# A change to a kernel

A Trainium2 kernel in Tile. Each change is traced through the code before it is run; then its result is given, and at the end why.

## The inputs

From the reference program:

~~~python
kernel_name = 'mk_recurrent_d1_jaxref_r4_dee1c3'
_drawn_inputs = setup_inputs
def setup_inputs(seed: int=0):
    np.random.seed(seed)
    _w = jnp.asarray
    def _L0_attn_setup():
        import jax, jax.numpy as jnp
        import numpy as np
        B, S, H = (4, 512, 512)
        key = jax.random.key(seed)
        k1, k2, k3 = jax.random.split(key, 3)
        xav_qkv = float(np.sqrt(6.0 / (H + 3 * H)))
        xav_out = float(np.sqrt(6.0 / (H + H)))
        return {'hidden_states': jax.random.normal(k1, (B, S, H), dtype=jnp.float32), 'w_qkv': jax.random.uniform(k2, (3 * H, H), minval=-xav_qkv, maxval=xav_qkv, dtype=jnp.float32), 'b_qkv': jnp.zeros((3 * H,), dtype=jnp.float32), 'w_out': jax.random.uniform(k3, (H, H), minval=-xav_out, maxval=xav_out, dtype=jnp.float32), 'b_out': jnp.zeros((H,), dtype=jnp.float32)}
    _L0_attn_in = _L0_attn_setup()
    def _L0_ffn_setup():
        import jax, jax.numpy as jnp
        import numpy as np
        TOP_K = 2
        EPS = 1e-06
        key = jax.random.key(seed)
        ks = jax.random.split(key, 5)
        B, S, D, E = (4, 512, 512, 8)
        sd = 1.0 / np.sqrt(D)
        return {'x': jax.random.normal(ks[0], (B, S, D), jnp.float32), 'router_w': jax.random.normal(ks[1], (D, E), jnp.float32) * sd, 'router_b': jnp.zeros((E,), jnp.float32), 'expert_w': jax.random.normal(ks[2], (E, D, D), jnp.float32) * sd, 'expert_b': jnp.zeros((E, D), jnp.float32), 'proj_w': jax.random.normal(ks[3], (D, D), jnp.float32) * sd, 'proj_b': jnp.zeros((D,), jnp.float32), 'norm_w': jnp.ones((D,), jnp.float32)}
    _L0_ffn_in = _L0_ffn_setup()
    _d = {'L0_attn_hidden_states': _L0_attn_in['hidden_states'], 'L0_attn_w_qkv': _L0_attn_in['w_qkv'], 'L0_attn_b_qkv': _L0_attn_in['b_qkv'], 'L0_attn_w_out': _L0_attn_in['w_out'], 'L0_attn_b_out': _L0_attn_in['b_out'], 'L0_ffn_router_w': _L0_ffn_in['router_w'], 'L0_ffn_router_b': _L0_ffn_in['router_b'], 'L0_ffn_expert_w': _L0_ffn_in['expert_w'], 'L0_ffn_expert_b': _L0_ffn_in['expert_b'], 'L0_ffn_proj_w': _L0_ffn_in['proj_w'], 'L0_ffn_proj_b': _L0_ffn_in['proj_b'], 'L0_ffn_norm_w': _L0_ffn_in['norm_w']}
    _x0 = _d['L0_attn_hidden_states']
    _d['L0_attn_hidden_states'] = jax.random.normal(jax.random.fold_in(jax.random.key(seed), 1), (2, 1024, 512), dtype=_x0.dtype)
    del _x0
    return _d
def setup_inputs(seed=0):
    import zlib
    import numpy as np
    out = dict(_drawn_inputs(seed))
    spreads = {'L0_attn_b_qkv': (0.0, 0.1),
     'L0_attn_b_out': (0.0, 0.1),
     'L0_ffn_router_b': (0.0, 0.446),
     'L0_ffn_expert_b': (0.0, 0.8),
     'L0_ffn_proj_b': (0.0, 0.387),
     'L0_ffn_norm_w': (1.0, 0.2)}
    factors = {}
    for name, (base, spread) in spreads.items():
        noise = np.random.default_rng([zlib.crc32(name.encode()), seed]).standard_normal(out[name].shape)
        drawn = base * np.exp(spread * noise) if base else spread * noise
        out[name] = jnp.asarray(drawn.astype(out[name].dtype))
    for name, factor in factors.items():
        out[name] = (out[name] * factor).astype(out[name].dtype)
    return out
~~~

## The kernel

This version passes the check below.

~~~python
import math
from contextlib import ExitStack
import concourse.bass as bass
import concourse.tile as tile
from concourse import mybir
from concourse.bass import ds, ts
from concourse.masks import make_identity
from concourse._compat import with_exitstack
FP = mybir.dt.float32
BF = mybir.dt.bfloat16
I32 = mybir.dt.int32
AF = mybir.ActivationFunctionType
ALU = mybir.AluOpType
AX = mybir.AxisListType
ENG = mybir.EngineType
PSUM = bass.MemoryType.PSUM
DRAM = bass.MemoryType.DRAM
P = 128
LN_EPS = 1e-5
RMS_EPS = 1e-6
LOWEST = -3.0e38
@with_exitstack
def kernel_body(
    ctx: ExitStack,
    tc: tile.TileContext,
    hidden: bass.AP,
    w_qkvT: bass.AP,
    b_qkv: bass.AP,
    w_outT: bass.AP,
    b_out: bass.AP,
    router_w: bass.AP,
    router_b: bass.AP,
    expert_w: bass.AP,
    expert_b: bass.AP,
    proj_w: bass.AP,
    proj_b: bass.AP,
    norm_w: bass.AP,
    out: bass.AP,
):
    nc = tc.nc
    B, S, H = hidden.shape
    E = router_w.shape[1]
    KC = H // P
    NTOK = B * S
    NT = NTOK // P
    ST = S // P
    G = 4
    SH = S // 512
    NS = 2 * NT + E - 1
    NSP = NS + 1
    scale = 1.0 / math.sqrt(H)
    x_d = hidden.rearrange("b (t p) h -> p (b t) h", p=P)
    out_d = out.rearrange("b (t p) h -> p (b t) h", p=P)
    const = ctx.enter_context(tc.tile_pool(name="const", bufs=1))
    keep = ctx.enter_context(tc.tile_pool(name="keep", bufs=1))
    dram = ctx.enter_context(tc.tile_pool(name="dram", bufs=1, space=DRAM))
    ps_big = ctx.enter_context(tc.tile_pool(name="ps_big", bufs=2, space=PSUM))
    ps_mm = ctx.enter_context(tc.tile_pool(name="ps_mm", bufs=4, space=PSUM))
    def pool(name, bufs=1, side="left"):
        guard = tc.tile_pool(name=name, bufs=bufs, side=side, reuse_waits="tile")
        return guard, guard.__enter__()
    def close(guard):
        guard.__exit__(None, None, None)
    free = set()
    def traced():
        return nc.cur_bb.bb.instructions
    def keep_order():
        last = {}
        for ins in traced():
            if ins.name in free:
                continue
            if ins.engine in last:
                tc.add_manual_dep(
                    ins,
                    last[ins.engine],
                    mybir.DependencyInfo(
                        mybir.DependencyClass.NoSync, mybir.DependencyReason.DATA
                    ),
                    reason="written order",
                )
            last[ins.engine] = ins.name
    pe, dve, act, gps, sp = nc.tensor, nc.vector, nc.scalar, nc.gpsimd, nc.sync
    QP = P // 4
    def put(d, rows):
        sp.dma_start(d.rearrange("q p f -> p q f"), rows.rearrange("p (q f) -> p q f", q=4))
    def take(z, d):
        sp.dma_start(z.rearrange("p i f -> p (i f)"), d.rearrange("q (a i) f -> (q a) (i f)", i=4))
    def turn(dst, z, order="(a i)"):
        dve.transpose(
            dst.rearrange(f"p j {order} -> p i j a", a=QP),
            z.rearrange("p i (j b) -> p i j b", b=QP),
        )
    def spread(eng, z, rows):
        for q in range(4):
            eng.dma_start(
                z[ts(q, QP)], rows[:, ts(q, P)].rearrange("(i a) f -> a i f", a=QP)
            )
    def turn_w(dst, z):
        for r in range(KC):
            dve.transpose(
                dst[:, :, ts(r, P)].rearrange("p j (i a) -> p i j a", a=QP),
                z[:, ts(r, 4), :].rearrange("p i (j b) -> p i j b", b=QP),
            )
    def in_turn(a):
        return a.rearrange("p (q j b) -> p j q b", q=4, b=QP)
    def own(a):
        return a.rearrange("p (j q b) -> p j q b", q=4, b=QP)
    xnT = [keep.tile([P, KC, S], FP, tag=f"xnT{b}", name=f"xnT{b}") for b in range(B)]
    vo = [keep.tile([P, ST, H], FP, tag=f"vo{b}", name=f"vo{b}") for b in range(B)]
    wqk = keep.tile([P, KC, H], FP, name="wqk")
    PW = 2 * P
    NPB = ST // 2
    qT = keep.tile([P, NPB, KC, PW], FP, name="qT")
    wqkT = qT.rearrange("p k c f -> p (k c f)").rearrange("p (n f) -> p n f", f=H)
    xn_d = dram.tile([NTOK, H], FP, name="xn_d")
    ho_d = dram.tile([NS * P, H], FP, name="ho_d")
    raw_guard, raw = pool("raw", side="right")
    ln_guard, ln = pool("ln")
    E1 = E + 1
    HH = H // 2
    rwvo = ln.tile([P, KC, H + E1], FP, name="rwvo")
    rw = rwvo[:, :, HH : HH + E1]
    halves = ((0, HH), (HH + E1, HH))
    x = {}
    def load_x(t):
        x[t] = ln.tile([P, H], FP, tag="x", name=f"x{t}", bufs=8)
        sp.dma_start(x[t], x_d[:, t, :])
    wv_in = raw.tile([P, KC, H], FP, name="wv_in")
    wZ = [raw.tile([P, H // QP, P], FP, tag=f"wZ{i}", name=f"wZ{i}") for i in range(2)]
    wo = raw.tile([P, KC, H], FP, name="wo")
    bqkv = const.tile([P, 3, KC], FP, name="bqkv")
    bqk = const.tile([P, 2, KC], FP, name="bqk")
    def load_wv(c):
        sp.dma_start(wv_in[:, c, :], w_qkvT[ts(c, P), ts(2, H)])
    def load_wo(n):
        sp.dma_start(
            wo[:, :, ts(n, HH)], w_outT[:, ts(n, HH)].rearrange("(c p) h -> p c h", p=P)
        )
    act.dma_start(bqkv, b_qkv.rearrange("p (i c) -> p i c", i=3))
    act.dma_start(rw[:, :, 0:E], router_w.rearrange("(c p) e -> p c e", p=P))
    load_wv(0)
    load_wo(0)
    for c in range(1, KC):
        load_wv(c)
    for t in range(2):
        load_x(t)
    load_wo(1)
    spread(sp, wZ[0], w_qkvT[:, ts(0, H)])
    for t in range(2, 8):
        load_x(t)
    ident = const.tile([P, P], FP, name="ident")
    make_identity(nc, ident)
    for q in range(4):
        for j in range(KC):
            gps.tensor_copy(bqk[ts(q, QP), :, j], bqkv[ts(j, QP), 0:2, q])
    ln_eps = const.tile([P, 1], FP, name="ln_eps")
    gps.memset(ln_eps, LN_EPS)
    rms_eps = const.tile([P, 1], FP, name="rms_eps")
    gps.memset(rms_eps, RMS_EPS)
    order = const.tile([P, E], FP, name="order")
    for e in range(E):
        gps.memset(order[:, e : e + 1], float(E - e))
    ones = const.tile([P, P], FP, name="ones")
    gps.memset(ones, 1.0)
    rb = const.tile([P, E1], FP, name="rb")
    gps.dma_start(rb[:, 0:E], router_b.partition_broadcast(P))
    bo = const.tile([P, H], FP, name="bo")
    mv = const.tile([P, NT, 2], FP, name="mv")
    std = const.tile([P, NT], FP, name="std")
    rstd = const.tile([P, NT], FP, name="rstd")
    shift = const.tile([P, NT], FP, name="shift")
    lg1 = const.tile([P, NT, E1], FP, name="lg1")
    lg = lg1[:, :, 0:E]
    ssq = const.tile([P, NT], FP, name="ssq")
    rms = const.tile([P, NT], FP, name="rms")
    rrms = const.tile([P, NT], FP, name="rrms")
    u = const.tile([P, KC], FP, name="u")
    csc = const.tile([P, NT], FP, name="csc")
    wp = const.tile([P, 2, 2, NT], FP, name="wp")
    wgt, pos = wp[:, 0], wp[:, 1]
    tok = const.tile([P, NSP], I32, name="tok")
    wgt_m = const.tile([P, 2, NT], FP, name="wgt_m")
    posi_m = const.tile([P, 2, NT], I32, name="posi_m")
    esl = const.tile([P, NSP], I32, name="esl")
    upper = const.tile([P, P], FP, name="upper")
    gps.memset(upper, 1.0)
    gps.affine_select(
        out=upper, in_=upper, pattern=[[1, P]], base=0, channel_multiplier=-1,
        compare_op=ALU.is_gt, fill=0.0,
    )
    iota = const.tile([P, P], FP, name="iota")
    gps.iota(
        iota, [[1, P]], base=0, channel_multiplier=0, allow_small_or_imprecise_dtypes=True
    )
    mixed = const.tile([P, QP, 4], FP, name="mixed")
    gps.iota(
        mixed, [[1, QP], [QP, 4]], base=0, channel_multiplier=0,
        allow_small_or_imprecise_dtypes=True,
    )
    number = const.tile([P, 1], FP, name="number")
    gps.iota(
        number, [[0, 1]], base=0, channel_multiplier=1, allow_small_or_imprecise_dtypes=True
    )
    mix = const.tile([P, P], FP, name="mix")
    gps.tensor_scalar(mix, mixed.rearrange("p a i -> p (a i)"), number, None, ALU.is_equal)
    tpart = const.tile([P, 2, NT, 2], FP, name="tpart")
    gps.iota(
        tpart[:, :, :, 0], [[0, 2], [1, NT]], base=0, channel_multiplier=0,
        allow_small_or_imprecise_dtypes=True,
    )
    gps.iota(
        tpart[:, :, :, 1], [[0, 2], [0, NT]], base=0, channel_multiplier=1,
        allow_small_or_imprecise_dtypes=True,
    )
    carry = const.tile([P, E, NT], FP, name="carry")
    gps.memset(carry, 1.0)
    gps.memset(carry[:, :, 0:1], 0.0)
    def weighted(w_, bias, name):
        s_ = raw.tile([P, H], FP, tag="s", name=name, bufs=3)
        for c in range(KC):
            b_ = bias[:, c : c + 1]
            if c:
                dve.scalar_tensor_tensor(s_, w_[:, c, :], b_, s_, ALU.mult, ALU.add)
            else:
                dve.tensor_scalar(s_, w_[:, c, :], b_, None, ALU.mult)
        return s_
    def columns(s_, name):
        ps = ps_mm.tile([P, 512], FP, tag="mm", name=name)
        for c in range(KC):
            pe.matmul(
                ps[:, c : c + 1], lhsT=s_[:, ts(c, P)], rhs=ones[:, 0:1], start=True, stop=True
            )
        return ps[:, 0:KC]
    DIRECT = 4
    def norm(g):
        gs = ts(g, 2)
        two = (2 * g, 2 * g + 1)
        for t in two:
            st = ln.tile([P, 6], FP, tag="bnst", name=f"bnst{t}", bufs=4)
            dve.bn_stats(st, x[t])
            dve.bn_aggr(mv[:, t, :], st)
        act.activation(
            std[:, gs], mv[:, gs, 1:2].rearrange("p t o -> p (t o)"), AF.Sqrt, bias=ln_eps
        )
        dve.reciprocal(rstd[:, gs], std[:, gs])
        dve.scalar_tensor_tensor(
            shift[:, gs], mv[:, gs, 0:1].rearrange("p t o -> p (t o)"), -1.0, rstd[:, gs],
            ALU.mult, ALU.mult,
        )
        for t in two:
            scaled = dict(bias=shift[:, t : t + 1], scale=rstd[:, t : t + 1])
            if t < DIRECT:
                xw[t] = raw.tile([P, H], FP, tag="xw", name=f"xw{t}", bufs=DIRECT)
                act.activation(xw[t], x[t], AF.Identity, **scaled)
            xn_[t] = ln.tile([P, H], FP, tag="xn", name=f"xn{t}", bufs=5)
            act.activation(in_turn(xn_[t]), own(x[t]), AF.Identity, **scaled)
        if two[0] >= DIRECT:
            for t in two:
                xs[t] = dram.tile([4, P, P], FP, tag="xn_s", name=f"xn_s{t}", bufs=6)
                put(xs[t], xn_[t])
        for t in two:
            if t + 8 < NT:
                load_x(t + 8)
        for t in two:
            sp.dma_start(xn_d[ts(t, P), :], xn_[t])
        if two[0] >= DIRECT:
            for t in two:
                xz[t] = ln.tile([P, 4, P], FP, tag="xz", name=f"xz{t}", bufs=6)
                take(xz[t], xs.pop(t))
    xs, xz, xn_, xw = {}, {}, {}, {}
    def turn_x(t):
        dst = xnT[t // ST][:, :, ts(t % ST, P)]
        if t >= DIRECT:
            turn(dst, xz.pop(t))
            return
        ps = ps_mm.tile([P, 512], FP, tag="mm", name=f"xt{t}").rearrange(
            "p (j f) -> p j f", j=KC
        )
        for j in range(KC):
            pe.transpose(ps[:, j, :], xw[t][:, ts(j, P)], ident)
        dve.tensor_copy(dst, ps)
    wvT = {}
    def turn_wv(c):
        ps = ps_mm.tile([P, 512], FP, tag="mm", name=f"wvt{c}").rearrange(
            "p (o f) -> p o f", o=KC
        )
        for oc in range(KC):
            pe.transpose(ps[:, oc, :], wv_in[:, c, ts(oc, P)], ident)
        wvT[c] = raw.tile([P, KC, P], FP, name=f"wvT{c}")
        dve.tensor_copy(wvT[c], ps)
    def product_vo(n, hc):
        at_, size = halves[n]
        ps = ps_mm.tile([P, 512], FP, tag="mm", name=f"pvo{hc}_{n}")
        for c in range(KC):
            pe.matmul(
                ps[:, :size],
                lhsT=wvT[hc][:, c, :],
                rhs=wo[:, c, ts(n, HH)],
                start=(c == 0),
                stop=(c == KC - 1),
            )
        act.copy(rwvo[:, hc, at_ : at_ + size], ps[:, :size])
    turn_wv(0)
    turn_wv(1)
    for hc in range(KC):
        product_vo(0, hc)
        if hc + 2 < KC:
            turn_wv(hc + 2)
        if hc == 2:
            norm(0)
    turn_w(wqkT[:, 0:KC], wZ[0])
    product_vo(1, 0)
    norm(1)
    bb = raw.tile([P, KC], FP, name="bb")
    dve.tensor_tensor(bb, bqkv[:, 0, :], bqkv[:, 1, :], ALU.mult)
    product_vo(1, 1)
    sq_ = weighted(wqkT[:, 0:KC], bqk[:, 1], "sq")
    product_vo(1, 2)
    norm(2)
    product_vo(1, 3)
    pbb = ps_mm.tile([P, 512], FP, tag="mm", name="pbb")
    pe.matmul(pbb[:, 0:KC], lhsT=ones, rhs=bb, start=True, stop=True)
    dve.tensor_reduce(rb[:, E:E1], pbb[:, 0:KC], AX.X, ALU.add)
    turn_x(0)
    turn_x(1)
    dve.tensor_copy(rw[:, :, E], columns(sq_, "pw"))
    for t in range(NT):
        if t % 2 == 0 and t + 6 < NT:
            norm(t // 2 + 3)
        if t + 2 < NT:
            turn_x(t + 2)
        pv = ps_big.tile([P, 2, 512], FP, tag="big", name=f"pv{t}")
        for n, cols in enumerate((ds(0, HH + E1), ds(HH + E1, HH))):
            for c in range(KC):
                pe.matmul(
                    pv[:, n, : HH + E1 * (1 - n)],
                    lhsT=xnT[t // ST][:, c, ts(t % ST, P)],
                    rhs=rwvo[:, c, cols],
                    start=(c == 0),
                    stop=(c == KC - 1),
                )
        dst = vo[t // ST][:, t % ST, :].rearrange("p (n f) -> p n f", n=2)
        act.copy(dst, pv[:, :, 0:HH])
        dve.tensor_tensor(lg1[:, t, :], pv[:, 0, HH : HH + E1], rb, ALU.add)
        if t == 1:
            spread(sp, wZ[1], w_qkvT[:, ts(1, H)])
        if t == 2:
            gps.dma_start(bo, b_out.partition_broadcast(P))
        if t == 4:
            turn_w(wqkT[:, KC:], wZ[1])
        if t == 6:
            sk_ = weighted(wqkT[:, KC:], bqk[:, 0], "sk")
        if t == 8:
            vb = weighted(wo, bqkv[:, 2], "vb")
        if t == 9:
            dve.tensor_copy(u, columns(sk_, "pu"))
        if t == 11:
            pvb = ps_mm.tile([P, 512], FP, tag="mm", name="pvb")
            pe.matmul(pvb, lhsT=ones, rhs=vb, start=True, stop=True)
            dve.tensor_tensor(bo, pvb, bo, ALU.add)
            close(raw_guard)
            ew_guard, ewp = pool("ew", side="right")
            ew = ewp.tile([P, E, KC, H], FP, name="ew")
        if t == 12:
            for e in range(E):
                sp.dma_start(ew[:, e], expert_w[e].rearrange("(c p) f -> p c f", p=P))
    close(ln_guard)
    eb_guard, ebp = pool("eb", side="right")
    eb = ebp.tile([P, E, H], FP, name="eb")
    sp.dma_start(eb, expert_b.partition_broadcast(P))
    def queries(oc):
        ps = ps_big.tile([P, SH, 512], FP, tag="big", name=f"pq{oc}")
        for half in range(SH):
            for c in range(KC):
                pe.matmul(
                    ps[:, half, :],
                    lhsT=wqk[:, c, ts(oc, P)],
                    rhs=xnT[0][:, c, ts(half, 512)],
                    start=(c == 0),
                    stop=(c == KC - 1),
                )
        act.activation(
            qT[:, :, oc, :],
            ps.rearrange("p a (k f) -> p (a k) f", f=PW),
            AF.Identity,
            bias=u[:, oc : oc + 1],
        )
    def queries_of(k):
        for oc in range(KC):
            ps = ps_mm.tile([P, 512], FP, tag="mm", name=f"pr{k}_{oc}")
            for c in range(KC):
                pe.matmul(
                    ps[:, :PW],
                    lhsT=wqk[:, c, ts(oc, P)],
                    rhs=xnT[1][:, c, ts(k, PW)],
                    start=(c == 0),
                    stop=(c == KC - 1),
                )
            act.activation(qT[:, k, oc, :], ps[:, :PW], AF.Identity, bias=u[:, oc : oc + 1])
    def product(hc):
        ps = ps_mm.tile([P, 512], FP, tag="mm", name=f"pqk{hc}")
        for c in range(KC):
            pe.matmul(
                ps,
                lhsT=wqkT[:, c, ts(hc, P)],
                rhs=wqkT[:, KC + c, :],
                start=(c == 0),
                stop=(c == KC - 1),
            )
        act.copy(wqk[:, hc, :], ps)
    rt_guard, rt = pool("rt")
    def bc(a):
        return a.unsqueeze(2).to_broadcast([P, NT, E])
    hot = rt.tile([P, 2, NT, E], FP, name="hot")
    def first_max(src, n):
        m = rt.tile([P, NT], FP, name=f"m{n}")
        dve.tensor_reduce(m, src, AX.X, ALU.max)
        key = rt.tile([P, NT, E], FP, name=f"key{n}")
        dve.tensor_tensor(key, src, bc(m), ALU.is_equal)
        dve.tensor_tensor(
            key, key, order.unsqueeze(1).to_broadcast([P, NT, E]), ALU.mult
        )
        km = rt.tile([P, NT], FP, name=f"km{n}")
        dve.tensor_reduce(km, key, AX.X, ALU.max)
        dve.tensor_tensor(hot[:, n], key, bc(km), ALU.is_equal)
        return m
    m1 = first_max(lg, 0)
    rest = rt.tile([P, NT, E], FP, name="rest")
    dve.scalar_tensor_tensor(rest, hot[:, 0], LOWEST, lg, ALU.mult, ALU.add)
    m2 = first_max(rest, 1)
    ex = rt.tile([P, NT], FP, name="ex")
    dve.tensor_tensor(ex, m2, m1, ALU.subtract)
    act.activation(ex, ex, AF.Exp)
    both = rt.tile([P, E, NT], FP, name="both")
    dve.tensor_tensor(both.rearrange("p e t -> p t e"), hot[:, 0], hot[:, 1], ALU.add)
    upto = rt.tile([P, E, NT], FP, name="upto")
    def flat(a):
        return a.rearrange("p a b -> p (a b)")
    dve.tensor_tensor_scan(flat(upto), flat(carry), flat(both), 0.0, ALU.mult, ALU.add)
    before = rt.tile([P, E, NT], FP, name="before")
    dve.tensor_tensor(before, upto, both, ALU.subtract)
    product(0)
    product(1)
    pk = ps_mm.tile([P, 512], FP, tag="mm", name="pk")
    pe.matmul(pk[:, 0:E], lhsT=ones, rhs=upto[:, :, NT - 1], start=True, stop=True)
    pr_ = ps_mm.tile([P, 512], FP, tag="mm", name="prank")
    pe.matmul(pr_[:, : E * NT], lhsT=upper, rhs=flat(both), start=True, stop=False)
    pe.matmul(pr_[:, : E * NT], lhsT=ones, rhs=flat(before), start=False, stop=True)
    cnt = rt.tile([P, E], I32, name="cnt")
    dve.tensor_scalar(cnt, pk[:, 0:E], float(P - 1), None, ALU.add)
    dve.tensor_scalar(cnt, cnt, 7, None, ALU.logical_shift_right)
    nsl = rt.tile([P, E], FP, name="nsl")
    dve.tensor_copy(nsl, cnt)
    end = rt.tile([P, E], FP, name="end")
    dve.tensor_tensor_scan(end, ones[:, 0:E], nsl, 0.0, ALU.mult, ALU.add)
    first = rt.tile([P, E], FP, name="first")
    dve.tensor_tensor(first, end, nsl, ALU.subtract)
    dve.tensor_scalar(first, first, float(P), None, ALU.mult)
    row = rt.tile([P, E, NT], FP, name="row")
    dve.tensor_tensor(
        row,
        pr_[:, : E * NT].rearrange("p (e t) -> p e t", e=E),
        first.unsqueeze(2).to_broadcast([P, E, NT]),
        ALU.add,
    )
    for n in range(2):
        dve.tensor_tensor(
            hot[:, n], hot[:, n], row.rearrange("p e t -> p t e"), ALU.mult
        )
    dve.tensor_reduce(pos, hot, AX.X, ALU.add)
    loi = rt.tile([P, 2, NT], I32, name="loi")
    dve.tensor_copy(loi, pos)
    dve.tensor_scalar(loi, loi, P - 1, None, ALU.bitwise_and)
    lo = rt.tile([P, 2, NT], FP, name="lo")
    dve.tensor_copy(lo, loi)
    hi = rt.tile([P, 2, NT], FP, name="hi")
    dve.tensor_tensor(hi, pos, lo, ALU.subtract)
    dve.tensor_scalar(hi, hi, 1.0 / P, None, ALU.mult)
    tsel = rt.tile([P, 2 * NT, 2, NSP], BF, name="tsel")
    hsel = rt.tile([P, 2 * NT, NSP], BF, name="hsel")
    dve.tensor_tensor(
        hsel,
        iota[:, 0:NSP].unsqueeze(1).to_broadcast([P, 2 * NT, NSP]),
        flat(hi).unsqueeze(2).to_broadcast([P, 2 * NT, NSP]),
        ALU.is_equal,
    )
    tp = tpart.rearrange("p n t k -> p (n t) k")
    for k in range(2):
        dve.tensor_tensor(
            tsel[:, :, k, :],
            hsel,
            tp[:, :, k].unsqueeze(2).to_broadcast([P, 2 * NT, NSP]),
            ALU.mult,
        )
    product(2)
    product(3)
    queries(0)
    pt_ = ps_mm.tile([P, 512], FP, tag="mm", name="ptok")
    LG = 8
    for g in range(2 * NT // LG):
        lsel = rt.tile([P, LG, P], BF, tag="lsel", name=f"lsel{g}", bufs=4)
        dve.tensor_tensor(
            lsel,
            mixed.rearrange("p a i -> p (a i)").unsqueeze(1).to_broadcast([P, LG, P]),
            flat(lo)[:, ts(g, LG)].unsqueeze(2).to_broadcast([P, LG, P]),
            ALU.is_equal,
        )
        for j in range(LG):
            i = g * LG + j
            pe.matmul(
                pt_[:, : 2 * NSP],
                lhsT=lsel[:, j, :],
                rhs=tsel[:, i].rearrange("p k s -> p (k s)"),
                start=(i == 0),
                stop=(i == 2 * NT - 1),
            )
    tk = rt.tile([P, 2, NSP], FP, name="tk")
    dve.tensor_copy(tk.rearrange("p k s -> p (k s)"), pt_[:, : 2 * NSP])
    dve.scalar_tensor_tensor(
        tok, tk[:, 0, :], float(P), tk[:, 1, :], ALU.mult, ALU.add
    )
    past = rt.tile([P, NSP, E], FP, name="past")
    dve.tensor_tensor(
        past,
        iota[:, 0:NSP].unsqueeze(2).to_broadcast([P, NSP, E]),
        end.unsqueeze(1).to_broadcast([P, NSP, E]),
        ALU.is_ge,
    )
    npast = rt.tile([P, NSP], FP, name="npast")
    dve.tensor_reduce(npast, past, AX.X, ALU.add)
    dve.tensor_scalar(esl, npast, float(E - 1), None, ALU.min)
    den2 = rt.tile([P, NT], FP, name="den2")
    dve.tensor_scalar(den2, ex, 1.0, None, ALU.add)
    dve.reciprocal(wgt[:, 0], den2)
    dve.tensor_tensor(wgt[:, 1], ex, wgt[:, 0], ALU.mult)
    dve.tensor_scalar(csc, lg1[:, :, E], scale, None, ALU.mult)
    close(rt_guard)
    queries(1)
    pm = ps_mm.tile([P, 512], FP, tag="mm", name="pm")
    pe.matmul(
        pm[:, : 4 * NT], lhsT=mix, rhs=wp.rearrange("p k n t -> p (k n t)"), start=True, stop=True
    )
    pm_ = pm[:, : 4 * NT].rearrange("p (k n t) -> p k n t", k=2, n=2)
    dve.tensor_copy(wgt_m, pm_[:, 0])
    dve.tensor_copy(posi_m, pm_[:, 1])
    for oc in range(2, KC):
        queries(oc)
    pw_guard, pwp = pool("pw")
    pw = pwp.tile([P, KC, H], FP, name="pw")
    mo_guard, mo = pool("mo", bufs=3)
    LR = 8
    regs, xg, xs, sz, gT = {}, {}, {}, {}, {}
    def expert_of(s):
        if s % LR == 0:
            n = min(LR, NS - s)
            was = len(traced())
            _, got = nc.values_load_multi_w_load_instructions(
                esl[0:1, s : s + n],
                engines=(ENG.PE, ENG.DVE),
                min_val=0,
                max_val=E - 1,
                skip_runtime_bounds_check_because="a count of comparisons, held below E",
            )
            regs.update({s + i: r for i, r in enumerate(got)})
            free.update(ins.name for ins in traced()[was:])
        return regs.pop(s)
    def gather(s):
        xg[s] = mo.tile([P, H], FP, tag="xg", name=f"xg{s}")
        gps.indirect_dma_start(
            out=xg[s],
            out_offset=None,
            in_=xn_d,
            in_offset=bass.IndirectOffsetOnAxis(ap=tok[:, s : s + 1], axis=0),
        )
    def put_s(s):
        xs[s] = dram.tile([4, P, P], FP, tag="xs", name=f"xs{s}", bufs=4)
        put(xs[s], xg.pop(s))
    def take_s(s):
        sz[s] = mo.tile([P, 4, P], FP, tag="sz", name=f"sz{s}")
        take(sz[s], xs.pop(s))
    def turn_s(s):
        gT[s] = mo.tile([P, KC, P], FP, tag="gT", name=f"gT{s}", bufs=2)
        turn(gT[s], sz.pop(s), "(i a)")
    def expert(s):
        r = expert_of(s)
        ph = ps_mm.tile([P, 512], FP, tag="mm", name=f"ph{s}")
        g_ = gT.pop(s)
        for c in range(KC):
            pe.matmul(
                ph,
                lhsT=g_[:, c, :],
                rhs=ew[:, ds(r, 1), c, :].rearrange("p e f -> p (e f)"),
                start=(c == 0),
                stop=(c == KC - 1),
            )
        h = mo.tile([P, H], FP, tag="h", name=f"h{s}")
        dve.tensor_tensor(
            h, ph, eb[:, ds(r, 1), :].rearrange("p e f -> p (e f)"), ALU.add
        )
        act.activation(h, h, AF.Silu)
        act.dma_start(ho_d[ts(s, P), :], h)
    steps = ((gather, 4), (put_s, 3), (take_s, 2), (turn_s, 1), (expert, 0))
    def pipeline(steps, i, n):
        for step, lead in steps:
            if 0 <= i + lead < n:
                step(i + lead)
    for s in range(-steps[0][1], NS):
        pipeline(steps, s, NS)
        if s == LR:
            for q in range(4):
                sp.dma_start(
                    pw[ts(q, QP)], proj_w[ts(q, P), :].rearrange("(j b) f -> b j f", b=QP)
                )
    close(mo_guard)
    close(eb_guard)
    close(ew_guard)
    KH = KC // 2
    NP = NT // 2
    at_guard, at = pool("at", bufs=2)
    cm_guard, cm = pool("cm", bufs=2)
    pb = cm.tile([P, H], FP, name="pb", bufs=1)
    nw = cm.tile([P, H], FP, name="nw", bufs=1)
    hg, cs, cz, ct, xr, y = {}, {}, {}, {}, {}, {}
    ps_, pz, pT, den, rden, base = {}, {}, {}, {}, {}, {}
    sw, tw = {}, {}
    def left(k):
        a_ = qT[:, k % NPB]
        return [a_[:, ds(h * KH, KH), ts(i, P)] for i in range(2) for h in range(2)]
    def right(b):
        return [xnT[b][:, ds(h * KH, KH), ts(n, 512)] for h in range(2) for n in range(2)]
    def sum_left(k):
        a11, a12, a21, a22 = left(k)
        w_ = at.tile([P, 3, KH, P], FP, tag="sw", name=f"sw{k}")
        s2, s3, s4 = (w_[:, i] for i in range(3))
        gps.tensor_tensor(s3, a11, a21, ALU.subtract)
        gps.tensor_tensor(a21, a21, a22, ALU.add)
        gps.tensor_tensor(s2, a21, a11, ALU.subtract)
        gps.tensor_tensor(s4, a12, s2, ALU.subtract)
        sw[k] = a21, s2, s3, s4
    def sum_right(b):
        b11, b12, b21, b22 = right(b)
        w_ = at.tile([P, 3, KH, 512], FP, tag="tw", name=f"tw{b}", bufs=1)
        t2, t3, t4 = (w_[:, i] for i in range(3))
        dve.tensor_tensor(t3, b22, b12, ALU.subtract)
        dve.tensor_tensor(b12, b12, b11, ALU.subtract)
        dve.tensor_tensor(t2, b22, b12, ALU.subtract)
        dve.tensor_tensor(t4, b21, t2, ALU.subtract)
        tw[b] = b12, t2, t3, t4
    def fetch(t):
        hg[t] = []
        for n in range(2):
            g_ = cm.tile([P, H], FP, tag=f"hg{n}", name=f"hg{n}_{t}")
            gps.indirect_dma_start(
                out=g_,
                out_offset=None,
                in_=ho_d,
                in_offset=bass.IndirectOffsetOnAxis(ap=posi_m[:, n, t : t + 1], axis=0),
            )
            hg[t].append(g_)
    def combine(t):
        a_, b_ = hg.pop(t)
        act.activation(a_, a_, AF.Copy, scale=wgt_m[:, 0, t : t + 1])
        cb = cm.tile([P, H], FP, tag="cb", name=f"cb{t}")
        dve.scalar_tensor_tensor(cb, b_, wgt_m[:, 1, t : t + 1], a_, ALU.mult, ALU.add)
        cs[t] = dram.tile([4, P, P], FP, tag="cs", name=f"cs{t}", bufs=4)
        put(cs[t], cb)
    def take_c(t):
        cz[t] = cm.tile([P, 4, P], FP, tag="cz", name=f"cz{t}")
        take(cz[t], cs.pop(t))
        xr[t] = cm.tile([P, H], FP, tag="xr", name=f"xr{t}")
        sp.dma_start(xr[t], xn_d[ts(t, P), :])
    def turn_c(t):
        ct[t] = cm.tile([P, KC, P], FP, tag="ct", name=f"ct{t}")
        turn(ct[t], cz.pop(t), "(i a)")
        gps.tensor_tensor(in_turn(xr[t]), in_turn(xr[t]), own(pb), ALU.add)
    def project(t):
        po = ps_mm.tile([P, 512], FP, tag="mm", name=f"po{t}")
        c_ = ct.pop(t)
        for c in range(KC):
            pe.matmul(
                po, lhsT=c_[:, c, :], rhs=pw[:, c, :], start=(c == 0), stop=(c == KC - 1)
            )
        y[t] = cm.tile([P, H], FP, tag="y", name=f"y{t}", bufs=4)
        dve.tensor_tensor(own(y[t]), own(po), in_turn(xr.pop(t)), ALU.add)
        act.activation(po, y[t], AF.Square, accum_out=ssq[:, t : t + 1])
    def gates(ts_):
        g_ = ds(ts_[0], len(ts_))
        act.activation(rms[:, g_], ssq[:, g_], AF.Sqrt, bias=rms_eps, scale=1.0 / H)
        dve.reciprocal(rrms[:, g_], rms[:, g_])
        for t in ts_:
            base[t] = cm.tile([P, H], FP, tag="base", name=f"base{t}", bufs=4)
            sp.dma_start(base[t], x_d[:, t, :])
            dve.scalar_tensor_tensor(y[t], y[t], rrms[:, t : t + 1], nw, ALU.mult, ALU.mult)
            act.activation(y[t], y[t], AF.Silu)
            bg = cm.tile([P, H], FP, tag="bg", name=f"bg{t}", bufs=1)
            gps.tensor_tensor(bg, bo, y[t], ALU.mult)
            gps.tensor_tensor(base[t], base[t], bg, ALU.add)
    def softmax(t, sc):
        nm = at.tile([P, 1], FP, tag="nm", name=f"nm{t}")
        dve.tensor_reduce(nm, sc, AX.X, ALU.max)
        ct_ = csc[:, t : t + 1]
        dve.tensor_scalar(nm, nm, -scale, ct_, ALU.mult, ALU.subtract)
        dve.tensor_tensor(nm, nm, ct_, ALU.add)
        pr = at.tile([P, S], FP, tag="pr", name=f"pr{t}")
        den[t] = at.tile([P, 1], FP, tag="den", name=f"den{t}", bufs=4)
        act.activation(in_turn(pr), own(sc), AF.Exp, bias=nm, scale=scale, accum_out=den[t])
        ps_[t] = dram.tile([4, P, 2 * P], FP, tag="ps", name=f"ps{t}", bufs=4)
        put(ps_[t], pr)
    def inverse(t):
        rden[t] = at.tile([P, 1], FP, tag="rden", name=f"rden{t}", bufs=4)
        dve.reciprocal(rden[t], den.pop(t))
    def scores(t):
        sc = ps_big.tile([P, SH, 512], FP, tag="big", name=f"sc{t}")
        for half in range(SH):
            for c in range(KC):
                pe.matmul(
                    sc[:, half, :],
                    lhsT=qT[:, t // 2 % NPB, c, ts(t % 2, P)],
                    rhs=xnT[t // ST][:, c, ts(half, 512)],
                    start=(c == 0),
                    stop=(c == KC - 1),
                )
        softmax(t, sc.rearrange("p a f -> p (a f)"))
        inverse(t)
    def pair_scores(k):
        a11, a12, a21, a22 = left(k)
        b11, b12, b21, b22 = right(k // NPB)
        (s1, s2, s3, s4), (t1, t2, t3, t4) = sw.pop(k), tw[k // NPB]
        sc = at.tile([P, 2, 2, 512], FP, tag="sc", name=f"sc{k}", bufs=1)
        c11, c12, c21, c22 = (sc[:, i, n] for i in range(2) for n in range(2))
        banks = []
        def times(l_, r_):
            if not banks:
                big = ps_big.tile([P, 2, 512], FP, tag="big", name=f"pp{k}")
                banks.extend((big[:, 0], big[:, 1]))
            ps = banks.pop(0)
            for c in range(KH):
                pe.matmul(
                    ps, lhsT=l_[:, c, :], rhs=r_[:, c, :], start=(c == 0), stop=(c == KH - 1)
                )
            return ps
        def plus(dst, ps, other):
            dve.tensor_tensor(dst, ps, other, ALU.add)
        act.copy(c11, times(a11, b11))
        yield
        plus(c12, times(s2, t2), c11)
        yield
        plus(c21, times(s3, t3), c12)
        yield
        p5 = times(s1, t1)
        plus(c22, p5, c21)
        plus(c12, p5, c12)
        yield
        plus(c21, times(a22, t4), c21)
        yield
        p3 = times(s4, b22)
        softmax(2 * k + 1, sc[:, 1].rearrange("p n f -> p (n f)"))
        plus(c12, p3, c12)
        yield
        plus(c11, times(a12, b21), c11)
        softmax(2 * k, sc[:, 0].rearrange("p n f -> p (n f)"))
        yield
    def take_p(t):
        pz[t] = at.tile([P, 4, 2 * P], FP, tag="pz", name=f"pz{t}")
        take(pz[t], ps_.pop(t))
    def turn_p(t):
        pT[t] = at.tile([P, ST, P], FP, tag="pT", name=f"pT{t}")
        turn(pT[t], pz.pop(t))
    def attend(t, widths):
        b, qt = divmod(t, ST)
        p_, g_, x_, r_ = pT.pop(t), y.pop(t), base.pop(t), rden.pop(t)
        o = at.tile([P, H], FP, tag="o", name=f"o{t}")
        at_ = 0
        for w_ in widths:
            cols = ds(at_, w_)
            po = ps_mm.tile([P, 512], FP, tag="mm", name=f"so{t}_{at_}")
            for kt in range(ST):
                pe.matmul(
                    po[:, :w_],
                    lhsT=p_[:, kt, :],
                    rhs=vo[b][:, kt, cols],
                    start=(kt == 0),
                    stop=(kt == ST - 1),
                )
            o_ = o[:, cols]
            dve.scalar_tensor_tensor(o_, po[:, :w_], r_, g_[:, cols], ALU.mult, ALU.mult)
            dve.tensor_tensor(o_, o_, x_[:, cols], ALU.add)
            sp.dma_start(out_d[:, t, cols], o_)
            at_ += w_
    def both_of(step, k):
        if k < NP:
            for t in (2 * k, 2 * k + 1):
                step(t)
    both_of(fetch, 0)
    sum_left(1)
    scores(0)
    both_of(combine, 0)
    both_of(fetch, 1)
    take_p(0)
    scores(1)
    both_of(take_c, 0)
    sp.dma_start(pb, proj_b.partition_broadcast(P))
    take_p(1)
    sum_right(0)
    queries_of(0)
    for k in range(NP):
        more = k + 1 < NP
        if more:
            n = pair_scores(k + 1)
            if k:
                both_of(turn_c, k + 1)
            next(n)
            next(n)
            next(n)
            turn_p(2 * k)
            next(n)
            if k == 0:
                both_of(turn_c, 0)
                both_of(combine, 1)
            next(n)
            turn_p(2 * k + 1)
            next(n)
            next(n)
            if k == 0:
                both_of(take_c, 1)
                queries_of(1)
                both_of(project, 0)
                sp.dma_start(nw, norm_w.partition_broadcast(P))
                both_of(inverse, 1)
                gates((0, 1))
                both_of(turn_c, 1)
                both_of(fetch, 2)
                both_of(project, 1)
                gates((2, 3))
                both_of(combine, 2)
            else:
                if k + 1 < NPB:
                    queries_of(k + 1)
                both_of(combine, k + 2)
                both_of(project, k + 1)
                both_of(inverse, k + 1)
                gates((2 * k + 2, 2 * k + 3))
            both_of(take_c, k + 2)
            both_of(take_p, k + 1)
            if k + 2 == NPB:
                sum_right(1)
            if k + 2 < NP:
                sum_left(k + 2)
        else:
            both_of(turn_p, k)
        attend(2 * k, (H,))
        attend(2 * k + 1, (H,) if more else (HH, P, P))
        both_of(fetch, k + 3)
    for guard in (cm_guard, at_guard, pw_guard):
        close(guard)
    keep_order()
_INS = [
    "L0_attn_hidden_states",
    "L0_attn_w_qkv",
    "L0_attn_b_qkv",
    "L0_attn_w_out",
    "L0_attn_b_out",
    "L0_ffn_router_w",
    "L0_ffn_router_b",
    "L0_ffn_expert_w",
    "L0_ffn_expert_b",
    "L0_ffn_proj_w",
    "L0_ffn_proj_b",
    "L0_ffn_norm_w",
]
def kernel(**inputs):
    import numpy as _np
    import concourse.bacc as _bacc
    import concourse.tile as _tile
    from concourse import mybir as _mybir
    from concourse.bass_utils import run_bass_kernel_spmd as _run
    laid = {n: _np.asarray(inputs[n]) for n in _INS}
    laid["L0_attn_w_qkv"] = laid["L0_attn_w_qkv"].T
    laid["L0_attn_w_out"] = laid["L0_attn_w_out"].T
    laid["L0_attn_b_qkv"] = laid["L0_attn_b_qkv"].reshape(-1, 128).T
    nc = _bacc.Bacc("TRN2", target_bir_lowering=False, num_devices=1)
    arrays, args = {}, []
    for name in _INS:
        a = _np.ascontiguousarray(laid[name])
        arrays[f"in_{name}_dram"] = a
        args.append(
            nc.dram_tensor(
                f"in_{name}_dram", a.shape, _mybir.dt.from_np(a.dtype), kind="ExternalInput"
            ).ap()
        )
    shape = inputs["L0_attn_hidden_states"].shape
    args.append(
        nc.dram_tensor(
            "out_0_dram", shape, _mybir.dt.from_np(_np.dtype("float32")), kind="ExternalOutput"
        ).ap()
    )
    with _tile.TileContext(nc) as tc:
        kernel_body(tc, *args)
    r = _run(nc, [arrays], core_ids=[0])
    return r.results[0]["out_0_dram"]
~~~

## The check

Each version is built for the chip and then run in the instruction-level simulator with its race detector on. The run must end, and the outputs must be finite and agree with the reference within bounds. A version can fail by a data race, a semaphore race, a deadlock, NaN or inf, wrong values, a read of memory that it has not written, or a refusal by the build. The simulator fills memory that was never written with NaN and refuses most reads of bytes that still belong to an earlier tile. Tile gives a tile its slot at its first write; tiles of one tag take their slots in the order in which the code first writes them, while other ready work may be reordered; a deadlock over slots is found when the kernel is built.

## Change 1, to the kernel above

~~~diff
--- before.py
+++ after.py
@@ -54,11 +54,11 @@
     const = ctx.enter_context(tc.tile_pool(name="const", bufs=1))
     keep = ctx.enter_context(tc.tile_pool(name="keep", bufs=1))
     dram = ctx.enter_context(tc.tile_pool(name="dram", bufs=1, space=DRAM))
-    ps_big = ctx.enter_context(tc.tile_pool(name="ps_big", bufs=2, space=PSUM))
     ps_mm = ctx.enter_context(tc.tile_pool(name="ps_mm", bufs=4, space=PSUM))
-    def pool(name, bufs=1, side="left"):
-        guard = tc.tile_pool(name=name, bufs=bufs, side=side, reuse_waits="tile")
+    def pool(name, bufs=1, side="left", **where):
+        guard = tc.tile_pool(name=name, bufs=bufs, side=side, reuse_waits="tile", **where)
         return guard, guard.__enter__()
+    ps_guard, ps_big = pool("ps_big", bufs=2, space=PSUM)
     def close(guard):
         guard.__exit__(None, None, None)
     free = set()
@@ -385,9 +385,9 @@
             AF.Identity,
             bias=u[:, oc : oc + 1],
         )
-    def queries_of(k):
+    def queries_of(k, bank):
         for oc in range(KC):
-            ps = ps_mm.tile([P, 512], FP, tag="mm", name=f"pr{k}_{oc}")
+            ps = bank(f"pr{k}_{oc}")
             for c in range(KC):
                 pe.matmul(
                     ps[:, :PW],
@@ -721,19 +721,14 @@
                     stop=(c == KC - 1),
                 )
         softmax(t, sc.rearrange("p a f -> p (a f)"))
-        inverse(t)
     def pair_scores(k):
         a11, a12, a21, a22 = left(k)
         b11, b12, b21, b22 = right(k // NPB)
         (s1, s2, s3, s4), (t1, t2, t3, t4) = sw.pop(k), tw[k // NPB]
         sc = at.tile([P, 2, 2, 512], FP, tag="sc", name=f"sc{k}", bufs=1)
         c11, c12, c21, c22 = (sc[:, i, n] for i in range(2) for n in range(2))
-        banks = []
         def times(l_, r_):
-            if not banks:
-                big = ps_big.tile([P, 2, 512], FP, tag="big", name=f"pp{k}")
-                banks.extend((big[:, 0], big[:, 1]))
-            ps = banks.pop(0)
+            ps = ps_s.tile([P, 512], FP, tag="s", name=f"pp{k}")
             for c in range(KH):
                 pe.matmul(
                     ps, lhsT=l_[:, c, :], rhs=r_[:, c, :], start=(c == 0), stop=(c == KH - 1)
@@ -798,60 +793,59 @@
     both_of(fetch, 1)
     take_p(0)
     scores(1)
+    close(ps_guard)
+    ps_guard, ps_s = pool("ps_s", bufs=4, space=PSUM)
     both_of(take_c, 0)
     sp.dma_start(pb, proj_b.partition_broadcast(P))
     take_p(1)
+    sp.dma_start(nw, norm_w.partition_broadcast(P))
     sum_right(0)
-    queries_of(0)
+    both_of(inverse, 0)
+    queries_of(0, lambda name: ps_mm.tile([P, 512], FP, tag="mm", name=name))
     for k in range(NP):
         more = k + 1 < NP
         if more:
             n = pair_scores(k + 1)
             if k:
                 both_of(turn_c, k + 1)
+                if k + 2 < NP:
+                    sum_left(k + 2)
             next(n)
             next(n)
+            if k == 0:
+                both_of(combine, 1)
+                both_of(take_c, 1)
             next(n)
             turn_p(2 * k)
             next(n)
             if k == 0:
                 both_of(turn_c, 0)
-                both_of(combine, 1)
             next(n)
             turn_p(2 * k + 1)
             next(n)
             next(n)
             if k == 0:
-                both_of(take_c, 1)
-                queries_of(1)
+                both_of(turn_c, 1)
+                sum_left(2)
+                both_of(fetch, 2)
+            if k + 1 < NPB:
+                queries_of(k + 1, lambda name: ps_s.tile([P, 512], FP, tag="s", name=name))
+            both_of(combine, k + 2)
+            if k == 0:
                 both_of(project, 0)
-                sp.dma_start(nw, norm_w.partition_broadcast(P))
-                both_of(inverse, 1)
-                gates((0, 1))
-                both_of(turn_c, 1)
-                both_of(fetch, 2)
-                both_of(project, 1)
-                gates((2, 3))
-                both_of(combine, 2)
-            else:
-                if k + 1 < NPB:
-                    queries_of(k + 1)
-                both_of(combine, k + 2)
-                both_of(project, k + 1)
-                both_of(inverse, k + 1)
-                gates((2 * k + 2, 2 * k + 3))
+            both_of(project, k + 1)
+            both_of(fetch, k + 3)
+            both_of(inverse, k + 1)
+            both_of(take_p, k + 1)
+            gates(range(0, 4) if k == 0 else (2 * k + 2, 2 * k + 3))
             both_of(take_c, k + 2)
-            both_of(take_p, k + 1)
             if k + 2 == NPB:
                 sum_right(1)
-            if k + 2 < NP:
-                sum_left(k + 2)
         else:
             both_of(turn_p, k)
         attend(2 * k, (H,))
         attend(2 * k + 1, (H,) if more else (HH, P, P))
-        both_of(fetch, k + 3)
-    for guard in (cm_guard, at_guard, pw_guard):
+    for guard in (cm_guard, at_guard, pw_guard, ps_guard):
         close(guard)
     keep_order()
 _INS = [
~~~

### Trace

1. The diff, hunk by hunk.
 - Pools: `ps_big` moves below `ps_mm` and opens through `pool(...)`, which gains `**where`.
 - `queries_of(k, bank)`: the caller supplies the PSUM tile.
 - `scores` drops `inverse(t)`; `times` takes one-bank tiles of tag "s" from `ps_s`.
 - Before the loop: `ps_big` closes, `ps_s` opens (4 bufs), the `nw` load moves up, and `both_of(inverse, 0)` is added.
 - Loop: `sum_left`, `combine`, `take_c(1)`, `turn_c(1)`, `fetch`, `project`, `inverse`, `take_p` and `gates` change places. These touch, among others, tags hg, cb, cs, cz, xr, ct, y, base, den, rden, pz and sw.
 - The end: `ps_guard` is closed too.

2. PSUM space. `ps_mm` has 4 one-bank slots and `ps_big` has 2 slots of `[P, 2, 512]` FP32, two banks each, so 4 + 4 = 8 banks. `ps_s` has 4 slots of one bank in place of `ps_big`, again 8. `ps_s` is a closure name bound before the first `next(n)`. The last "big" tile is that of `scores(1)`, written before the close, and `reuse_waits="tile"` stays on the new pool. Nothing later uses `ps_big`. The space fits.

3. Is a bank of tag "s" overwritten while still read? A pair makes seven products over four slots. The fifth product, `times(a22, t4)`, takes the slot of the first, whose only reader is `act.copy(c11, ...)`, written earlier. `p5` has two readers, `plus(c22, p5, c21)` and `plus(c12, p5, c12)`, both written before four more tiles are. In `queries_of` each tile's ACT read directly follows its matmuls. Every reader precedes the reuse, so no conflict.

4. Do the moved `sum_left` calls read the right queries? NPB = 4 and NP = 8. At k=1, `sum_left(3)` reads `qT[:, 3]` of batch 0, which `queries_of(3)` overwrites only at k=2, after pair 3. At k=2, `sum_left(4)` reads `qT[:, 0]`, written by `queries_of(0)` before the loop. At k=5, `sum_left(7)` reads `qT[:, 3]`, written at k=2. Tag "sw" has 2 slots, and at k=1 `sw1` has already been consumed by pair 1. `sum_right(1)` at k=2 still follows `queries_of(3)` and pair 3. This one closes.

5. Inverses: `den0` and `den1` are written by `scores`, then read by `both_of(inverse, 0)`. In the loop `inverse(k + 1)` follows the seven steps of pair k+1, so its two `den` entries exist. `rden` has four slots; `attend` pops two each trip. No key is missing.

6. Now the slots of the combine chain. `cm` opens with `bufs=2`; "cz", "xr" and "ct" name no other count, so each has two slots. Before the loop, `both_of(take_c, 0)` fills cz0, cz1, xr0 and xr1. The accessors of xr0 are its load, the GpSimd add in `turn_c(0)`, and the DVE line in `project(0)`: `dve.tensor_tensor(own(y[t]), own(po), in_turn(xr.pop(t)), ALU.add)`.

7. The first trip, k=0, in written order: two steps of pair 1; `combine` of tiles 2, 3; `take_c` of tiles 2, 3; a step; `turn_p(0)`; a step; `turn_c` of tiles 0, 1; a step; `turn_p(1)`; two steps; `turn_c` of tiles 2, 3; `sum_left(2)`; `fetch` of tiles 4, 5; `queries_of(1)`; `combine` of tiles 4, 5; `project` of tiles 0, 1.
 So `take_c(2)` writes into slots whose last readers are written later. Does that lock, or only delay?

8. First cz. On the SP queue, `take(cz[2], ...)` waits for cz0's release, which is the DVE transpose of `turn_c(0)`. Ahead of that transpose on DVE stand pair-1 adds, `combine` of tiles 2, 3 and `turn_p(0)`. Pair 1 needs PE and `sw1`; `pz0` was loaded before the loop; hg2 and hg3 were fetched before it. None of these needs an SP transfer written after `take_c(2)`. That is only a delay.

9. Then ct. `turn_c(2)` first writes ct2, whose slot is ct0's; ct0 is read by the PE matmuls of `project(0)`, written later but on another engine. PE reaches them after pair 1 and `queries_of(1)`. Their banks are freed by DVE adds written before `turn_c(2)` and by ACT reads. The ACT instructions in between come from `combine` of tiles 2, 3, whose hg2 and hg3 were fetched before the loop, and from softmax 3 and 2, whose inputs are also earlier on DVE. So the matmuls of `project(0)` can run while DVE waits, and ct0 is freed. Again a delay, not a lock.

10. Then xr. `take_c(2)` next issues `sp.dma_start(xr[t], xn_d[ts(t, P), :])` for t=2, which takes xr0's slot and so waits for the DVE add of `project(0)`. What lies ahead of that add on DVE? By step 7, `turn_c(2)` and `turn_c(3)`. `turn_c(3)` transposes cz3. cz3 is loaded by `take(cz[3], ...)` in `take_c(3)`, on SP behind the xr2 load.
 The ring:
 - SP: the xr2 load waits for the DVE add of `project(0)`;
 - DVE: that add stands behind `turn_c(3)`;
 - `turn_c(3)` waits for the cz3 load;
 - SP: the cz3 load stands behind the xr2 load.

11. Could the scheduler slip one past another? `keep_order()` adds, for every instruction not in `free`, an edge from the previous instruction of the same engine, with reason "written order". `free` holds only the register loads made in `expert_of`. So neither SP nor DVE may swap these. Could xr2 find another slot? Two slots hold xr0 and xr1; the DVE reader of xr1 in `project(1)` is later still. The ring stays closed.

12. Does the earlier order have the ring? There `both_of(take_c, 1)` is followed by `project` of tiles 0, 1, and `turn_c` of tiles 2, 3 comes only after. DVE reaches the add with nothing of cz3 ahead of it, xr0 frees, SP moves on. The ring is made by moving `both_of(turn_c, 1)` above `both_of(project, 0)`.

13. Remaining places. From k=1 on, `turn_c(k + 1)` comes at the trip's start, after `project(k)` of the trip before, so the ring occurs only at k=0. The "y" and "base" tags have four slots: at k=0 `project` fills y0 to y3, and `gates(range(0, 4))` covers the contiguous tiles with `ds(0, 4)`. `nw` is loaded before `gates` reads it.

14. Weighing. Values and PSUM appear sound, while the ring in steps 10 and 11 is present on every schedule, since both queues are held to written order and xr has only two slots. The forecast is a slot deadlock, met when the kernel is built, before any value is computed.

Verdict before the run: it deadlocks (chance of passing: 4 in 100).

### Result

The version deadlocked.

~~~text
DeadlockException: Deadlock detected!
Tile xr2_1929 (needed by I-1930, InstDMACopy from kernel.py::671) is waiting for a slot of tag 'xr' of pool 'cm' (bufs=2); all of that tag's slots are held by xr0_1865, xr1_1869.
If the tiles on a line above must be live at the same time, raise bufs= for their tag or give some of them another tag.
  line 891, in kernel: with _tile.TileContext(nc) as tc:
~~~

## Trying a fix

Step 10 found this fault: the message's xr2 is the load in `take_c(2)`, and xr0 and xr1 hold both slots of tag 'xr' in pool 'cm' (bufs=2). The repair puts `project` of tiles 0 and 1 ahead of `turn_c` of tiles 2 and 3.

~~~diff
--- before.py
+++ after.py
@@ -826,5 +826,4 @@
             next(n)
             if k == 0:
-                both_of(turn_c, 1)
                 sum_left(2)
                 both_of(fetch, 2)
@@ -834,4 +833,5 @@
             if k == 0:
                 both_of(project, 0)
+                both_of(turn_c, 1)
             both_of(project, k + 1)
             both_of(fetch, k + 3)
~~~

The DVE adds of `project(0)` and `project(1)` now need nothing queued behind the xr2 load. `combine` of tiles 4 and 5 still precedes them, but its gathers now precede the GpSimd adds on xr2 and xr3, and its cb slots are freed by puts written before `take_c(2)`. No buffer count or space changes. What remains is a fault that the deadlock hid, perhaps in the PSUM pool handover. Chance of passing: 88 in 100.

The patched version passed the check.

The pass confirms that neither xr ring remains and that no fault in the PSUM handover shows in the simulator; the patched version was not run on a chip. The patch cures the fault for the check. It gives up having the transposes of tiles 2 and 3 before `queries_of(1)` and `project(0)`, and keeps the rest of the change. Four `xr` slots would open both rings by the slot rule, at 4 KiB more per partition. Counted from the code, the tiles of the pools open at that point would then take just over 208 KiB per partition, and the Trainium skill's page "SBUF — State Buffer" gives about 208 KiB as usable, so it may not fit; it was not tried.

## Why change 1 failed

The rule, from the slot rule of the check and from the code: when all slots of a tag are held, the old tile's last use must be reachable without the new tile's first write and without anything that needs that write or is queued behind it. Before the change, `both_of(project, 0)` stood above `both_of(turn_c, 1)`, which kept that reader clear.

A second ring, read from the code, lay in the same lines. On GpSimd the add of `turn_c(2)`, which needs the new tile's load, preceded `both_of(fetch, 2)`. Those gathers feed `combine(4)`, whose DVE instruction precedes the add of `project(0)`, for which that load waits. Its rule is the same, with the path running through a third engine. Moving `both_of(turn_c, 1)` below `both_of(project, 0)` also places it below the gathers, so the one move opens both rings. No run tested the second ring alone.

On a chip. The build stops while the instructions are being ordered, so no program exists and nothing reaches a chip.

The trace in hindsight. The forecast of a slot deadlock was right. Step 10 decided it, with step 11 ruling out a swap on SP or DVE; both hold. Step 10 listed `turn_c(2)` and `turn_c(3)` ahead of the add but not `combine` of tiles 4 and 5, which closed the second ring through GpSimd. In the patched version the `cz2` load of step 8 still waits for `turn_c(0)`, and its pass shows that wait to be a delay. The wait for `ct0` in step 9 now falls after the matmuls of `project(0)` in the written order, so the pass does not test that step as it stood. The pass agrees with the slot, query and inverse checks of steps 2 to 5 in the simulator.

To carry over. When a reordering moves a consumer stage earlier under a forced written order, take each tag's slot count and check that the old tile's last reader is not queued, on any engine, behind work that needs the new tile's first write or an instruction queued after it.
